# A change to a kernel

A Trainium2 kernel in raw Bass. Each change is traced through the code before it is run; then its result is given, and at the end why.

## The inputs

The reference program's inputs, by name, type and shape:

~~~text
L0_attn_x: float32 [4, 2048, 256]
L0_attn_W_in: float32 [256, 264]
L0_attn_b_in: float32 [264]
L0_attn_W_g: float32 [264, 8]
L0_attn_b_g: float32 [8]
L0_attn_W_out: float32 [264, 256]
L0_attn_b_out: float32 [256]
L0_ffn_wg: float32 [32, 256]
L0_ffn_w1: float32 [32, 256, 256]
L0_ffn_w2: float32 [32, 256, 256]
L0_ffn_w3: float32 [32, 256, 256]
L0_ffn_sw1: float32 [256, 256]
L0_ffn_sw2: float32 [256, 256]
L0_ffn_sw3: float32 [256, 256]
~~~

## The kernel

This version passes the check below. Parts that the changes do not touch are left out, as marked.

~~~python
import concourse.bass as bass
from concourse import mybir
from contextlib import ExitStack
F32 = mybir.dt.float32
F32R = mybir.dt.float32r
BF16 = mybir.dt.bfloat16
I32 = mybir.dt.int32
U32 = mybir.dt.uint32
ALU = mybir.AluOpType
ACT = mybir.ActivationFunctionType
X = mybir.AxisListType.X
P = 128
D = 256
KD = D // P
B, S = 4, 2048
N = B * S
TILES = N // P
GT = 4
GN = GT * P
GROUPS = N // GN
SD = 8
E = 32
EG = 8
KEEP_GROUPS = 4
K = 4
CAP = int(1.25 * N * K / E)
PAIR = 2 * P
PAIRS = CAP // PAIR - 1
# ... lines 29 to 35 stand in the diff
FAR = 65536.0
CHUNK = 2
CHUNKS = TILES // CHUNK
SLOTS = 4
POOL_ADDS = range(13, CHUNKS - 1, 2)
A_PAIRS = N // PAIR
LEAD = 3
# ... lines 43 to 47 left out
ALL_SCATTERED = 16 + SCATTERS * (GROUPS // SLOTS)
AHEAD = 3
NORM_STEPS = 4
ROUTE_STEPS = 32
def build(nc, x, w_in, b_in, w_g, b_g, w_out, b_out, wg, w1, w2, w3, sw1, sw2, sw3, out):
    ctx = ExitStack()
    with ctx:
# ... lines 55 to 66 left out
        w_hl = [sb(f"w_hl{n}", [P, 6, KD, D], F32R) for n in range(2)]
        raw = sb("raw", [P, 3, KD * D])
        rows = [sb(f"rows{n}", [P, GT, ROW]) for n in range(SLOTS)]
# ... lines 70 to 76 left out
        before = sb("before", [P, P], BF16)
# ... lines 78 to 83 left out
        gate_bias = sb("gate_bias", [SD, 1])
        b_in_state = sb("b_in_state", [SD, 1])
        stats = sb("stats", [P, GT, 6])
        mean_var = sb("mean_var", [P, SLOTS * GT, 2])
        sd = sb("sd", [P, SLOTS * GT])
        rstd = sb("rstd", [P, SLOTS * GT])
        shift = sb("shift", [P, SLOTS * GT])
# ... lines 91 to 110 left out
        with ExitStack() as first_phase:
# ... lines 112 to 116 left out
            wch = sb_first("wch", [P, KD, D])
            wcl = sb_first("wcl", [P, KD, D])
            wo = sb_first("wo", [P, D])
            state_hl = sb_first("state_hl", [P, GN])
            seen_two = sb_first("seen_two", [P, GROUPS, 2], BF16)
# ... lines 122 to 125 left out
        landed = sb("landed", [1, 2 * AHEAD * SLOTS], I32)
        y_idx = sb("y_idx", [P, PAIRS + 1, 2], U32)
        y_more = [sb(f"y_more{n}", [P, 2 * D]) for n in range(PAIRS)]
        gate, omg, states = raw[0:SD, 0, 0:PAIR], raw[0:SD, 1, 0:PAIR], raw[0:SD, 2, :]
        norm_scratch = [raw[:, 0, PAIR + n * SLOTS * GT:PAIR + (n + 1) * SLOTS * GT] for n in range(3)]
# ... lines 131 to 133 left out
        needed = ex[0:1, :, :].rearrange("p t e -> p (t e)")[:, 0:2 * AHEAD * GROUPS]
        needed_sum = dest_top[0:1, :, :].rearrange("p t e -> p (t e)")[:, 0:2 * AHEAD * SLOTS]
# ... lines 136 to 138 left out
        zero_first = w_hl[0][:, 5, :, :].rearrange("p k c -> p (k c)")[:, 0:ROW].bitcast(F32)
# ... lines 140 to 147 left out
        s_win = carve(P, KD * (D + SD)).rearrange("p (k c) -> p k c", k=KD)
        s_wout = carve(P, KD * D).rearrange("p (k c) -> p k c", k=KD)
        s_wout8 = carve(SD, D)
        s_wg = carve(P, KD * SD).rearrange("p (k c) -> p k c", k=KD)
        s_wg8 = carve(SD, SD)
        s_wr = carve(E, D)
        s_bin = carve(P, KD)
        s_bg = carve(SD, 1)
        s_bout = carve(1, D)
        s_wint = carve(P, KD * D).rearrange("p (k c) -> p k c", k=KD)
        s_wint8 = carve(SD, D)
        s_one = carve(1, 1)
        bias_low = carve(1, D)
        s_norm = [carve(P, SLOTS * GT) for _ in range(3)]
        xt, pb = bank("xt"), bank("pb")
        h1, h3, yb, gb = bank("h1"), bank("h3"), bank("yb"), bank("gb")
        ls = [bank("ls0"), bank("ls1")]
        banks = [xt, pb, h1, h3, yb, gb] + ls
        def x_high(p):
            r = (p + 2) % 4
            return xh[:, :, r * PAIR:r * PAIR + PAIR] if r < 2 else w_hl[0][:, 2 * r - 4, :, :]
        def x_low(p):
            r = (p + 2) % 4
            return xl[:, :, r * PAIR:r * PAIR + PAIR] if r < 2 else w_hl[0][:, 2 * r - 3, :, :]
        def state_tile(p):
            r = (p + 2) % 4
# ... lines 174 to 182 stand in the diff
        def bank_tiles(c):
            return banks[c % len(banks)][:, :].rearrange("p (t c) -> p t c", t=CHUNK)
        folded = pb[:, D:D + KD * SD]
        bias_row = h1[0:1, D:2 * D]
        pos = pb[:, 0:GT * E].rearrange("p (t e) -> p t e", t=GT)
        cnt, cnt_two = pb[:, 0:E], pb[:, E:E + 2 * (GROUPS - 1)]
        x_half = sem("x_half")
        x_loaded = [sem(f"x_loaded{n}") for n in range(SLOTS)]
# ... lines 191 to 194 left out
        bias_moved = sem("bias_moved")
        consts_ready = sem("consts_ready")
        fills_ready = sem("fills_ready")
        dve_consts = sem("dve_consts")
        bias_low_ready = sem("bias_low_ready")
        setup_pe = sem("setup_pe")
        setup_act = sem("setup_act")
# ... lines 202 to 208 left out
        xn_ready = sem("xn_ready")
# ... lines 210 to 212 left out
        xl_ready = sem("xl_ready")
        gb_ready = sem("gb_ready")
        tanh_ready = sem("tanh_ready")
        omg_ready = sem("omg_ready")
        gate_ready = sem("gate_ready")
        gated_in = sem("gated_in")
# ... lines 219 to 223 left out
        h3_ready = sem("h3_ready")
# ... lines 225 to 231 left out
        lt_ready = sem("lt_ready")
        lg_ready = sem("lg_ready")
        lg_taken = sem("lg_taken")
        ls_ready = sem("ls_ready")
# ... lines 236 to 244 left out
        scattered = [sem(f"scattered{n}") for n in range(SLOTS)]
# ... lines 246 to 249 left out
        raw_loaded = [sem(f"raw_loaded{n}") for n in range(3)]
        wh_ready = sem("wh_ready")
        wl_ready = sem("wl_ready")
# ... lines 253 to 266 left out
        def weight_view(w):
            return w.rearrange("(k p) n -> p k n", p=P)
# ... lines 269 to 287 left out
        def norm_chunk(g):
            return next(n for n, groups in enumerate(NORM_CHUNKS) if g in groups)
# ... lines 290 to 351 left out
        def _(sp):
            def load_x(g):
                if g >= SLOTS:
                    sp.wait_ge(x_loaded[g % SLOTS], 16 * (g // SLOTS))
                sp.dma_start(x_all[:, GT * g:GT * g + GT, :],
                             x_flat[GN * g:GN * g + GN, :].rearrange("(t p) c -> p t c", p=P)
                             ).then_inc(x_loaded[g % SLOTS], 16)
            def load_x_half(sm, tiles):
                sp.dma_start(x_all[:, tiles, :], x_flat[tiles.start * P:tiles.stop * P, :]
                             .rearrange("(t p) c -> p t c", p=P)).then_inc(sm, 16)
            load_x_half(x_half, slice(0, 2))
            load_x_half(x_loaded[0], slice(2, 4))
# ... lines 364 to 374 stand in the diff
                sp.wait_ge(z_ready, 2 * q + 2)
                sp.dma_start(y_dram[bass.ds(q * PAIR, PAIR), :].rearrange("(t p) c -> p t c", p=P),
                             yw[:, :, :]).then_inc(z_stored, 16)
            with sp.Fori(0, A_PAIRS - 2) as q:
                store_z(q)
            def load_raw(e, n):
                sp.wait_ge(wh_ready, 3 * e + 1 + n)
                sp.wait_ge(wl_ready, 3 * e + 1 + n)
                sp.dma_start(raw_view(n), (w1, w3, w2)[n][bass.ds(e, 1), :, :].rearrange("a (k p) n -> p (a k) n", p=P)
                             ).then_inc(raw_loaded[n], 16)
# ... lines 385 to 396 left out
            sp.wait_ge(state_low, A_PAIRS)
            sp.wait_ge(state_high2, A_PAIRS)
            sp.wait_ge(dispatch_ready, GROUPS)
# ... lines 400 to 403 left out
            sp.reg_mov(transposed, A_PAIRS)
            def rows_landed(e, j):
                first = (e * AHEAD + j) * SLOTS
                return [sp.value_load(landed[0:1, first + n:first + n + 1], min_val=16 + SCATTERS * (n == 0),
                                      max_val=ALL_SCATTERED) for n in range(SLOTS)]
            def load_rows(e, j, buf, free=True, zeros_too=False, by_group=False, values=None):
# ... lines 410 to 413 left out
                if by_group:
                    values = values or rows_landed(e, j)
                    for n in range(SLOTS):
# ... lines 417 to 426 left out
            def section(e, ahead):
                fifth = is_fifth(e)
                def next_first(buf):
                    if ahead:
# ... lines 431 to 448 left out
            sp.wait_ge(fills_ready, FILLS)
# ... lines 450 to 489 left out
            for c in range(CHUNKS):
                if c in POOL_ADDS:
                    sp.wait_ge(out_ready_pool, POOL_ADDS.index(c) + 1)
# ... lines 493 to 498 left out
        def _(pool):
# ... lines 500 to 511 left out
            high_states = w_hl[0][:, 4, :, :].rearrange("p k c -> p (k c)").bitcast(F32)
            pool.wait_ge(consts_ready, 9)
            fills = [0]
            def fill(to, value):
                fills[0] += 1
                pool.memset(to, value).then_inc(fills_ready, 1)
                pool.wait_ge(fills_ready, fills[0])
# ... lines 519 to 524 left out
            assert fills[0] == FILLS
            slot_bound = pool.to_reg(E * STRIDE - 1)
            token_bound = pool.to_reg(N - 1)
            def hold(sm, value):
                pool.wait_ge(sm, value)
                pool.sem_inc(held, 1)
# ... lines 531 to 536 stand in the diff
                for t in range(GT):
                    if t == 1 and g > 0:
                        hold(actl_ready, 2 * (2 * g))
                    elif t == 2 and g > 0:
                        hold(h3_ready, 2 * g + 1)
                    elif t == 3 and g > 0:
# ... lines 543 to 548 left out
            pool.wait_ge(z_stored, 16 * A_PAIRS)
# ... lines 550 to 595 left out
            hold(xh_ready, count.now() + (A_PAIRS + 1))
            hold(xl_ready, count.now() + (A_PAIRS + 1))
# ... lines 598 to 605 left out
        def _(pe):
# ... lines 607 to 619 left out
            def fold_gates():
                pe.wait_ge(small_loaded, 96)
                pe.wait_ge(dve_consts, DVE_CONSTS)
                pe.wait_ge(setup_act, 1)
# ... lines 624 to 629 left out
                for j in range(KD):
                    mm(gb[0:SD, 0:1], s_wg[:, j, :], s_bin[:, j:j + 1], start=(j == 0), stop=False)
                mm(gb[0:SD, 0:1], s_wg8, b_in_state[:, :], start=False, stop=True).then_inc(setup_pe, 1)
            def fold_states():
                pe.wait_ge(setup_loaded, 32)
                for m in range(KD):
                    for j in range(KD):
                        last = mm(ls[0][:, m * D:m * D + D], s_wint[:, j, m * P:m * P + P], s_wout[:, j, :],
                                  start=(j == 0), stop=(j == KD - 1))
                last.then_inc(setup_pe, 1)
                for j in range(KD):
                    mm(bias_row, s_bin[:, j:j + 1], s_wout[:, j, :], start=(j == 0), stop=False)
                mm(bias_row, s_one, s_bout, start=False, stop=True).then_inc(setup_pe, 1)
            def transposes(rows_t):
                for k in range(KD):
                    for t in range(2):
                        last = nc.tensor.transpose(xt[:, k * PAIR + t * P:k * PAIR + t * P + P],
                                                   rows_t[:, t, k * P:k * P + P], ident[:, :])
                last.then_inc(xt_ready, 1)
            def up(p, wts, high_of, low_of, between=None):
                pe.wait_ge(xh_ready, p + 1)
                pe.wait_ge(xl_ready, p + 1)
                for n, (dst, taken, made) in enumerate(((h1, silu_ready, h1_ready), (h3, act_ready, h3_ready))):
# ... lines 653 to 665 left out
            def down(p, wts, taken):
# ... lines 667 to 671 left out
                for t in range(2):
                    for k in range(KD):
                        c = k * PAIR + t * P
                        dst = yb[:, t * D:t * D + D]
# ... lines 676 to 689 left out
                    ins = mm(pos[:, t, :], ones[0:1, :], first_row[:, :], start=False, stop=True)
                ins.then_inc(pos_ready, 1)
            def s_inputs(p):
# ... lines 693 to 699 stand in the diff
                    if p > 0:
                        pe.wait_ge(ls_taken, 2 * p - 1 + t)
                    cols = slice(t * P, t * P + P)
                    for k in range(KD):
                        mm(dst[:, 0:D], high[:, k, cols], wch[:, k, :], start=(k == 0), stop=False)
                        mm(dst[:, 0:D], high[:, k, cols], wcl[:, k, :], start=False, stop=False)
                        mm(dst[:, 0:D], low[:, k, cols], wch[:, k, :], start=False, stop=False)
            def add_states(p):
                pe.wait_ge(state_high2, p + 1)
                pe.wait_ge(state_low, p + 1)
                for t in range(2):
                    mm(ls[t][:, 0:D], state_tile(p)[:, t * P:t * P + P], wo[:, :], start=False, stop=True
                       ).then_inc(ls_ready, 1)
            def transpose_tokens(p):
                if p < 2:
                    pe.wait_ge(xn_ready, p + 1)
                    pe.wait_ge(xn_ready_dve, p + 1)
                else:
                    pe.wait_ge(xn_ready, 2 * p)
# ... lines 719 to 734 stand in the diff
                    mm(dst, wgh[:, k, :], high[:, k, :], start=(k == 0), stop=False)
                    mm(dst, wgl[:, k, :], high[:, k, :], start=False, stop=False)
                    ins = mm(dst, wgh[:, k, :], low[:, k, :], start=False, stop=(k == KD - 1))
                ins.then_inc(gb_ready, 1)
            def logit_transposes(p):
                pe.wait_ge(lt_ready, p + 1)
# ... lines 741 to 744 left out
            def count_rows():
                pe.wait_ge(seen_ready, GROUPS + 1)
                mm(cnt, ones[:, :], seen[:, :], start=True, stop=True)
                mm(cnt_two, ones[:, :], seen_two[:, 1:GROUPS, :].rearrange("p g e -> p (g e)"),
# ... lines 749 to 752 left out
            pe.wait_ge(setup_act, GATES_ACT)
# ... lines 754 to 756 left out
            gate_inputs(1)
            logit_transposes(1)
            fold_states()
# ... lines 760 to 790 stand in the diff
            def look_ahead(q, buf, fills):
                pe.wait_ge(row_loaded[buf], fills * 16)
                pe.wait_ge(xh_ready, q + A_PAIRS)
                pe.wait_ge(xl_ready, q + A_PAIRS)
                transposes(row_in[buf])
            def down_before(q, wts):
                down(q + (A_PAIRS - 1), wts, [(y_ready, q * 2)])
# ... lines 798 to 800 left out
            down(A_PAIRS - 1, w_hl[1], [(z_ready, 2 * A_PAIRS - 2)])
            pe.wait_ge(z_ready, 2 * A_PAIRS)
            def pair(w_slot, next_buf, next_fill, w_before):
                q = count.now()
                cols = bass.ds((q % 2) * PAIR, PAIR)
                up(q + A_PAIRS, w_hl[w_slot], lambda k: xh[:, k, cols], lambda k: xl[:, k, cols],
                   lambda: look_ahead(q + 1, next_buf, next_fill))
                if w_before is not None:
                    down_before(q, w_hl[w_before])
# ... lines 810 to 812 left out
            def splits_ready(e):
                pe.wait_ge(wh_ready, e * 3 + 6)
                pe.wait_ge(wl_ready, e * 3 + 6)
# ... lines 816 to 836 left out
            down_before(count.now(), w_hl[1])
        @block.scalar
        def _(sc):
            av = nc.scalar.activation
            n_setup = [0]
            def done(ins):
                n_setup[0] += 1
                ins.then_inc(setup_act, 1)
            sc.dma_start(s_wg, w_g[0:D, :].rearrange("(k p) c -> p k c", p=P)).then_inc(small_loaded, 16)
            sc.dma_start(s_wg8, w_g[D:D + SD, :]).then_inc(small_loaded, 16)
            sc.dma_start(s_bin, b_in[0:D].rearrange("(k p) -> p k", p=P),
                           allow_slow_non_contiguous=True).then_inc(small_loaded, 16)
            sc.dma_start(b_in_state[:, :], b_in[D:D + SD].rearrange("(p a) -> p a", a=1)).then_inc(small_loaded, 16)
            sc.dma_start(s_bg, b_g.rearrange("(p a) -> p a", a=1)).then_inc(small_loaded, 16)
            sc.dma_start(s_bout, b_out.rearrange("(a p) -> a p", a=1)).then_inc(small_loaded, 16)
            def norm_sd(chunk):
                sc.wait_ge(var_ready, chunk + 1)
                cols = norm_cols(chunk)
                av(sd[:, cols], sd[:, cols], ACT.Sqrt).then_inc(sd_ready, 1)
            def normalise(g, tiles):
                slot = g % SLOTS
                sc.wait_ge(norm_ready, norm_chunk(g) + 1)
                if g >= SLOTS:
                    sc.wait_ge(scattered[slot], g // SLOTS * SCATTERS + 16)
                for t in tiles:
                    c = norm_column(g) + t
                    av(rows[slot][:, t, 0:D], x_all[:, g * GT + t, :], ACT.Identity, bias=shift[:, c:c + 1],
                       scale=rstd[:, c:c + 1]).then_inc(xn_ready, 1)
            def split_high(wts, loads, matrices=range(3)):
                for n in matrices:
                    sc.wait_ge(raw_loaded[n], loads)
                    av(wts[:, 2 * n, :, :], raw_view(n), ACT.Copy).then_inc(wh_ready, 1)
            def split_shared():
                for n in range(3):
                    sc.wait_ge(raw_loaded[n], 16)
                    av(w_hl[1][:, 2 * n, :, :], shared_raw(n), ACT.Copy).then_inc(wh_ready, 1)
            def exps(g):
                sc.wait_ge(centred, g + 1)
                av(ex[:, :, :], ex[:, :, :], ACT.Exp).then_inc(exp_ready, 1)
            def take_s(p):
                for t in range(2):
                    sc.wait_ge(ls_ready, 2 * p + t + 1)
                    av(s_all[:, 2 * p + t, :], ls[t][:, 0:D], ACT.Copy).then_inc(ls_taken, 1)
            def take_logits_t(p):
# ... lines 881 to 883 left out
                av(logits_t[:, :], gate_bank(p)[LOGIT_ROW:GATE_COLS, 0:PAIR], ACT.Copy).then_inc(lt_ready, 1)
            def take_logits(p):
# ... lines 886 to 889 left out
                av(logits[:, 2 * i:2 * i + 2, :], logit_bank(p).rearrange("p (t e) -> p t e", t=2), ACT.Copy
                   ).then_inc(lg_taken, 1)
            def xhigh(p, to, wait=None):
                sc.wait_ge(xt_ready, p + 1)
                if wait is not None:
                    sc.wait_ge(*wait)
                av(to, xt[:, :].rearrange("p (k t) -> p k t", k=KD), ACT.Copy).then_inc(xh_ready, 1)
# ... lines 897 to 906 left out
            def take_z(p):
# ... lines 908 to 910 left out
                av(yw[:, :, :].rearrange("p t c -> p (t c)"), yb[:, :], ACT.Copy).then_inc(z_ready, 2)
            def gates(p):
                sc.wait_ge(gb_ready, p + 1)
                if p > 0:
                    sc.wait_ge(states_ready, p)
                av(gate, gate_bank(p)[0:SD, 0:PAIR], ACT.Tanh, bias=gate_bias[:, :], scale=0.5).then_inc(tanh_ready, 1)
                sc.wait_ge(tanh_ready, p + 1)
                av(omg, gate, ACT.Copy, bias=0.5, scale=-0.5).then_inc(omg_ready, 1)
                sc.wait_ge(omg_ready, p + 1)
                av(gate, gate, ACT.Copy, bias=0.5, scale=0.5).then_inc(gate_ready, 1)
            def states_high(p):
                sc.wait_ge(states_ready, p + 1)
                if p > 3:
                    sc.wait_ge(ls_ready, 2 * p - 6)
                to = state_tile(p)
                av(to[0:SD, :], states[:, region(p % 2)], ACT.Copy).then_inc(state_high, 1)
                av(to[64:64 + SD, :], states[:, region(p % 2)], ACT.Copy).then_inc(state_high2, 1)
            sc.wait_ge(dve_consts, 1)
            av(warm[:, :], s_one, ACT.Sqrt)
            norm_sd(0)
            sc.wait_ge(setup_pe, 1)
            done(av(s_wint, h3[:, :].rearrange("p (j c) -> p j c", j=KD), ACT.Copy))
            sc.wait_ge(dve_consts, DVE_CONSTS)
            normalise(0, (0, 2))
            sc.wait_ge(setup_pe, 2)
# ... lines 936 to 956 stand in the diff
            done(av(wo[0:SD, :], s_wout8, ACT.Copy))
            done(av(wo[32:32 + SD, :], s_wout8, ACT.Copy))
# ... lines 959 to 1002 stand in the diff
            sc.wait_ge(counts_ready, 3)
            count.load_flags()
            xhigh(A_PAIRS, xh[:, :, region(0)], (h3_ready, A_PAIRS - 1))
            def pair(splits=(), w_next=None, loads=None, after_down=False, slot=0):
                q = count.now()
                p = q + A_PAIRS
                silu(p)
                xhigh(p + 1, xh[:, :, bass.ds(((q + 1) % 2) * PAIR, PAIR)], (h3_ready, p))
# ... lines 1011 to 1013 left out
                if splits:
                    split_high(w_hl[w_next], loads, splits)
# ... lines 1016 to 1040 left out
        def _(ve):
# ... lines 1042 to 1047 left out
            const(v.memset(wo[:, :].bitcast(F32), 0.0))
# ... lines 1049 to 1054 left out
            assert n_const[0] == DVE_CONSTS
# ... lines 1056 to 1060 left out
            def statistics(g):
                ve.wait_ge(*((x_loaded[g % SLOTS], g // SLOTS * 16 + 16) if g > 0 else (x_half, 16)))
                if g > 0:
                    ve.wait_ge(mean_ready, g * GT)
                for t in range(GT):
                    if g == 0 and t == 2:
                        ve.wait_ge(x_loaded[0], 16)
                    v.bn_stats(stats[:, t, :], x_all[:, g * GT + t, :]).then_inc(stats_ready, 1)
                settled(stats_ready, g * GT + GT, 1)
                for t in range(GT):
                    v.bn_aggr(mean_var[:, norm_column(g) + t, :], stats[:, t, :]).then_inc(mean_ready, 1)
            def variances(chunk):
                cols = norm_cols(chunk)
                ve.wait_ge(mean_ready, (NORM_CHUNKS[chunk][-1] + 1) * GT)
                v.tensor_scalar(sd[:, cols], mean_var[:, cols, 1], EPS_LN, None, ALU.add).then_inc(var_ready, 1)
# ... lines 1076 to 1078 left out
            def norm_prepare(chunk):
                half_var, rstd0, newton = s_norm if chunk < 3 else norm_scratch
                cols, done = norm_cols(chunk), chunk * NORM_STEPS
                ve.wait_ge(sd_ready, chunk + 1)
                v.tensor_scalar(half_var[:, cols], mean_var[:, cols, 1], -0.5, -0.5 * EPS_LN, ALU.mult, ALU.add)
                norm_link(v.reciprocal(rstd0[:, cols], sd[:, cols]), done + 1)
                norm_link(v.tensor_tensor(newton[:, cols], rstd0[:, cols], rstd0[:, cols], ALU.mult), done + 2)
                v.tensor_tensor(newton[:, cols], newton[:, cols], half_var[:, cols], ALU.mult).then_inc(norm_step, 1)
            def norm_finish(chunk):
                half_var, rstd0, newton = s_norm if chunk < 3 else norm_scratch
# ... lines 1089 to 1095 stand in the diff
                                       ).then_inc(norm_ready, 1)
            statistics(0)
            variances(0)
            n_setup = [0]
            def done(ins):
                n_setup[0] += 1
                ins.then_inc(setup_dve, 1)
            def split_low(wts, splits, matrices=range(3)):
# ... lines 1104 to 1114 stand in the diff
                if wait is not None:
                    ve.wait_ge(*wait)
                v.tensor_tensor(low, xt[:, :].rearrange("p (k t) -> p k t", k=KD), high.bitcast(F32), ALU.subtract
                                ).then_inc(xl_ready, 1)
            def gate_act(p):
                ve.wait_ge(h3_ready, p + 1)
                ve.wait_ge(silu_ready, p + 1)
                v.tensor_tensor(act[:, :], act[:, :], h3[:, :], ALU.mult).then_inc(act_ready, 1)
            def act_low(p):
                ve.wait_ge(acth_ready, 2 * p + 2)
                v.tensor_tensor(actl[:, :], act[:, :], acth[:, :].bitcast(F32), ALU.subtract).then_inc(actl_ready, 2)
            def recurrence(p):
                i = p % 2
                ve.wait_ge(gate_ready, p + 1)
                v.scalar_tensor_tensor(omg, gate_bank(p)[32:32 + SD, 0:PAIR], b_in_state[:, :], omg, ALU.add, ALU.mult
                                       ).then_inc(gated_in, 1)
                if p > 0:
                    ve.wait_ge(states_ready, p)
                    if p > 1:
                        ve.wait_ge(state_high2, p - 1)
                ve.wait_ge(gated_in, p + 1)
                last = GN - 1 if i == 0 else PAIR - 1
                v.tensor_tensor_scan(states[:, region(i)], gate, omg,
                                     0.0 if p % (2 * SLOTS) == 0 else states[:, last:last + 1],
                                     ALU.mult, ALU.add).then_inc(states_ready, 1)
            def states_low(p):
                ve.wait_ge(state_high, p + 1)
                to = state_tile(p)
                v.tensor_tensor(to[32:32 + SD, :], states[:, region(p % 2)], to[0:SD, :].bitcast(F32), ALU.subtract
                                ).then_inc(state_low, 1)
# ... lines 1145 to 1154 left out
            def route_centre(g):
                assert step[0] in (0, ROUTE_STEPS), step[0]
                step[0] = 0
                ve.wait_ge(lg_taken, 2 * g + 2)
                route_link(g, v.reduce_max(top[:, :], logits[:, :, :], X))
                v.tensor_tensor(ex[:, :, :], logits[:, :, :], over(top[:, :].unsqueeze(2), [P, GT, E]), ALU.subtract
# ... lines 1161 to 1185 left out
            def route_chosen(g):
                settled(route_step, g * ROUTE_STEPS + step[0])
                for t in range(GT):
                    v.max(e_top[:, t, 0:8], masked[:, t, 0:E]).then_inc(route_step, 1)
                step[0] += GT
                mark_best(g, e_marked, masked, e_top)
                v.tensor_scalar(chosen[:, :, :], e_marked[:, :, 0:E], MARK, None, ALU.is_ge).then_inc(chosen_ready, 1)
            def route_weights(g, slot):
                ve.wait_ge(chosen_ready, g + 1)
                route_link(g, v.tensor_tensor(sel[:, :, :], ex[:, :, :], chosen[:, :, :], ALU.mult))
                route_link(g, v.reduce_sum(sel_sum[:, :], sel[:, :, :], X))
                route_link(g, v.scalar_tensor_tensor(sel_sum[:, :], total[:, :], EPS_W, sel_sum[:, :], ALU.mult, ALU.add))
                route_link(g, v.reciprocal(sel_sum[:, :], sel_sum[:, :]))
                v.tensor_tensor(rows[slot][:, :, WCOL:ROW], sel[:, :, :],
                                over(sel_sum[:, :].unsqueeze(2), [P, GT, E]), ALU.mult).then_inc(route_step, 1)
                step[0] += 1
            def route_place(g):
                ve.wait_ge(pos_ready, g + 1)
                route_link(g, v.tensor_tensor(dest[:, :, :], pos, over(row_limit[:, :].unsqueeze(1), [P, GT, E]),
                                              ALU.is_ge))
                v.scalar_tensor_tensor(dest[:, :, :], dest[:, :, :], FAR, pos, ALU.mult, ALU.add).then_inc(pos_taken, 1)
                with nc.allow_low_precision(reason="small whole numbers"):
                    route_unlinked(g, v.reduce_sum(seen_new[:, :], chosen[:, :, :].rearrange("p t e -> p e t"), X))
                ve.wait_ge(pos_taken, g + 1)
                route_unlinked(g, v.scalar_tensor_tensor(dest[:, :, :], dest[:, :, :], 1.0, chosen[:, :, :],
                                                         ALU.add, ALU.mult))
            def route_send(g, slot):
                settled(route_step, g * ROUTE_STEPS + step[0])
                for t in range(GT):
                    v.max(dest_top[:, t, :], dest[:, t, :]).then_inc(route_step, 1)
                step[0] += GT
                ve.wait_ge(route_step, g * ROUTE_STEPS + step[0])
                v.tensor_scalar(dest_idx[slot][:, :, :], dest_top[:, :, 0:K], -1.0, None, ALU.add
                                ).then_inc(dispatch_ready, 1)
                if g < GROUPS - 1:
                    v.tensor_tensor(seen_two[:, g + 1, :], seen_two[:, g, :], seen_new[:, 0:2], ALU.add)
                v.tensor_tensor(seen[:, :], seen[:, :], seen_new[:, :], ALU.add).then_inc(seen_ready, 1)
                assert step[0] == ROUTE_STEPS, step[0]
            def count_rows():
# ... lines 1225 to 1231 left out
                for j in range(AHEAD):
                    dst = needed.rearrange("p (e j g) -> p j e g", e=2, j=AHEAD)[:, j, :, 1:GROUPS]
                    count_link(v.tensor_scalar(dst, cnt_two[0:1, :].rearrange("p (g e) -> p e g", e=2),
                                               float(PAIR * (j + 1)), None, ALU.is_lt))
                count_link(v.reduce_sum(needed_sum.rearrange("p (j n) -> p j n", n=SLOTS),
                                        needed.rearrange("p (j m n) -> p j n m", m=GROUPS // SLOTS, n=SLOTS), X))
# ... lines 1238 to 1258 left out
            norm_prepare(0)
            norm_finish(0)
# ... lines 1261 to 1263 left out
            done(v.tensor_copy(s_wint8, pb[0:SD, 0:D]))
            ve.wait_ge(setup_act, 3)
            done(v.tensor_tensor(wgl[:, :, LOGIT_ROW:GATE_COLS], h1[:, 0:KD * E].rearrange("p (k e) -> p k e", k=KD),
                                 wgh[:, :, LOGIT_ROW:GATE_COLS].bitcast(F32), ALU.subtract))
            done(v.tensor_tensor(wgl[:, :, 32:40], s_win[:, :, D:D + SD], wgh[:, :, 32:40].bitcast(F32), ALU.subtract))
            xlow(0, x_high(0), x_low(0))
            statistics(1)
            variances(1)
            ve.wait_ge(setup_pe, 3)
            done(v.tensor_scalar(gate_bias[:, :], gb[0:SD, 0:1], s_bg, 0.5, ALU.add, ALU.mult))
            ve.wait_ge(setup_act, GATES_ACT)
# ... lines 1275 to 1360 stand in the diff
            ve.wait_ge(row_loaded[3], 16)
            split_low(w_hl[0], 4, (2,))
            ve.wait_ge(scattered[1], ALL_SCATTERED)
# ... lines 1364 to 1371 left out
            def take_y_before(q, e, buf, uses):
                ve.wait_ge(down_ready, q + A_PAIRS)
                if not is_zero(uses):
                    ve.wait_ge(added[buf], uses)
                for t in range(2):
                    m = meta[:, bass.ds((q + 3) % 4, 1), t, :].rearrange("p a c -> p (a c)")
                    v.tensor_copy(y_idx[:, buf, t:t + 1], m[:, 0:1])
                    v.tensor_scalar(y_out[buf][:, t, :], yb[:, t * D:t * D + D], m[:, bass.ds(e + 1, 1)], None,
                                    ALU.mult).then_inc(y_ready, 1)
            ve.wait_ge(z_stored, 16 * A_PAIRS)
# ... lines 1382 to 1385 left out
            xlow(A_PAIRS, xh[:, :, region(0)], xl[:, :, region(0)], (h3_ready, A_PAIRS - 1))
            def pair(next_buf, next_fill, before, splits=(), w_next=None, split=None, after_down=False, slot=0):
                q = count.now()
                p = q + A_PAIRS
                take_meta(q + 1, next_buf, next_fill)
                cols = bass.ds(((q + 1) % 2) * PAIR, PAIR)
                xlow(p + 1, xh[:, :, cols], xl[:, :, cols], (h3_ready, p))
                gate_act(p)
                act_low(p)
# ... lines 1395 to 1398 left out
                if splits:
                    split_low(w_hl[w_next], split, splits)
                count.next(slot)
            def head_pair(body, **more):
                pair(body.next_buf, body.next_fill,
                     None if body.prev_e is None else (body.prev_e, body.y_buf, body.y_uses), **more)
# ... lines 1405 to 1435 left out
GATES_ACT, SETUP_ACT = 4, 8
GATES_DVE, SETUP_DVE = 5, 7
DVE_CONSTS = 9
FILLS = 7
# ... lines 1440 to 1455 left out
~~~

## The check

Each version is built for the chip and then run in the instruction-level simulator with its race detector on. The run must end, and the outputs must be finite and agree with the reference within bounds. A version can fail by a data race, a semaphore race, a deadlock, NaN or inf, wrong values, a read of memory that it has not written, or a refusal by the build. The simulator fills memory that was never written with NaN and refuses most reads of bytes that still belong to an earlier tile.

## Change 1, to the kernel above

~~~diff
--- before.py
+++ after.py
@@ -29,7 +29,7 @@
 STRIDE = CAP + PAIR
 LOGIT_ROW = 64
 GATE_COLS = LOGIT_ROW + E
-NORM_CHUNKS = ((0,), (1,), (2, 3), (4, 5, 6, 7), (8, 9, 10, 11), (12, 13, 14, 15))
+NORM_CHUNKS = ((0,), (1,), (2, 3), (4, 5), (6, 7), (8, 9, 10, 11), (12, 13, 14, 15))
 ROW = D + 1 + E
 TOK = D
 WCOL = D + 1
@@ -174,9 +174,9 @@
             flat = state_hl[:, :] if r < 2 else w_hl[0][:, 4, :, :].rearrange("p k c -> p (k c)")
             return flat[:, r % 2 * PAIR:r % 2 * PAIR + PAIR]
         def gate_bank(p):
-            return yb if p == 1 else gb
+            return (gb, yb, h3)[p] if p < LEAD else gb
         def logit_bank(p):
-            return ls[1][:, p * 2 * E:(p + 1) * 2 * E] if p < 2 else xt[:, 0:2 * E]
+            return ls[1][:, p * 2 * E:(p + 1) * 2 * E] if p < LEAD else xt[:, 0:2 * E]
         def shared_raw(n):
             flat = rows[2 + n // 2][:, :, :].rearrange("p t c -> p (t c)")
             return flat[:, n % 2 * KD * D:(n % 2 + 1) * KD * D].rearrange("p (k c) -> p k c", k=KD)
@@ -364,11 +364,11 @@
             sp.dma_start(s_win, w_in.rearrange("(k p) c -> p k c", p=P)).then_inc(win_loaded, 16)
             sp.dma_start(s_wr, wg).then_inc(wr_loaded, 16)
             load_x(1)
+            for n, w in enumerate((sw1, sw3, sw2)):
+                sp.dma_start(shared_raw(n), weight_view(w)).then_inc(raw_loaded[n], 16)
             sp.dma_start(s_wout, w_out[0:D, :].rearrange("(k p) c -> p k c", p=P)).then_inc(setup_loaded, 16)
             sp.dma_start(s_wout8, w_out[D:D + SD, :]).then_inc(setup_loaded, 16)
             load_x(2)
-            for n, w in enumerate((sw1, sw3, sw2)):
-                sp.dma_start(shared_raw(n), weight_view(w)).then_inc(raw_loaded[n], 16)
             for g in range(3, GROUPS):
                 load_x(g)
             def store_z(q):
@@ -531,6 +531,10 @@
             for n in range(SLOTS):
                 pool.dma_start(primer[0:1, :], wg[n:n + 1, 0:1]).then_inc(scattered[n], 16)
                 pool.wait_ge(scattered[n], 16)
+            for n in range(3):
+                pool.wait_ge(wh_ready, n + 1)
+                nc.gpsimd.tensor_tensor(w_hl[1][:, 2 * n + 1, :, :], shared_raw(n),
+                                        w_hl[1][:, 2 * n, :, :].bitcast(F32), ALU.subtract).then_inc(wl_ready, 1)
             for g in range(GROUPS):
                 slot = g % SLOTS
                 hold(dispatch_ready, g + 1)
@@ -693,7 +697,7 @@
                 if p == 0:
                     pe.wait_ge(setup_act, SETUP_ACT)
                     pe.wait_ge(setup_dve, SETUP_DVE)
-                    pe.wait_ge(lg_taken, 2)
+                    pe.wait_ge(lg_taken, LEAD)
                 high, low = x_high(p), x_low(p)
                 for t in range(2):
                     dst = ls[t]
@@ -719,16 +723,17 @@
                 if p > 0:
                     pe.wait_ge(xh_ready, p)
                     pe.wait_ge(xl_ready, p)
-                if p > 2:
+                if p > LEAD:
                     pe.wait_ge(lg_taken, p)
                 transposes(rows[p // 2 % SLOTS][:, p % 2 * 2:p % 2 * 2 + 2, :])
             def gate_inputs(p):
                 pe.wait_ge(xh_ready, p + 1)
                 pe.wait_ge(xl_ready, p + 1)
-                if p > 1:
-                    pe.wait_ge(tanh_ready, p if p > 2 else 1)
-                    pe.wait_ge(gated_in, p if p > 2 else 1)
-                    pe.wait_ge(lt_ready, p if p > 2 else 1)
+                if p >= LEAD:
+                    used = p if p > LEAD else 1
+                    pe.wait_ge(tanh_ready, used)
+                    pe.wait_ge(gated_in, used)
+                    pe.wait_ge(lt_ready, used)
                 high, low = x_high(p), x_low(p)
                 dst = gate_bank(p)[0:GATE_COLS, 0:PAIR]
                 for k in range(KD):
@@ -760,31 +765,36 @@
             transpose_tokens(2)
             positions(0)
             gate_inputs(2)
-            s_inputs(0)
+            transpose_tokens(3)
             logit_transposes(2)
             pe.wait_ge(wh_ready, 3)
             pe.wait_ge(wl_ready, 3)
             for p in range(A_PAIRS):
                 ahead = p + LEAD
-                if ahead < A_PAIRS:
-                    transpose_tokens(ahead)
-                if p == 0:
-                    pe.wait_ge(bias_moved, 16)
-                    pe.wait_ge(fills_ready, FILLS)
-                add_states(p)
                 def meanwhile():
                     if ahead < A_PAIRS:
                         gate_inputs(ahead)
+                    if p == 0:
+                        s_inputs(0)
+                        pe.wait_ge(bias_moved, 16)
+                        pe.wait_ge(fills_ready, FILLS)
+                    add_states(p)
                     if p > 0:
                         down(p - 1, w_hl[1], [(z_ready, 2 * p - 2)])
                     if ahead < A_PAIRS:
                         logit_transposes(ahead)
+                    if p == 0:
+                        pe.wait_ge(tanh_ready, LEAD)
+                        pe.wait_ge(gated_in, LEAD)
+                        pe.wait_ge(lt_ready, LEAD)
                     if p % 2 == 1 and p // 2 + 1 < GROUPS:
                         positions(p // 2 + 1)
                     if p == A_PAIRS - 2:
                         count_rows()
                 high, low = x_high(p), x_low(p)
                 up(p, w_hl[1], lambda k: high[:, k, :], lambda k: low[:, k, :], meanwhile)
+                if ahead + 1 < A_PAIRS:
+                    transpose_tokens(ahead + 1)
                 if p + 1 < A_PAIRS:
                     s_inputs(p + 1)
             count = PairCounter(pe, "pe")
@@ -936,21 +946,22 @@
             done(av(wgh[:, :, LOGIT_ROW:GATE_COLS], h1[:, 0:KD * E].rearrange("p (k e) -> p k e", k=KD), ACT.Copy))
             done(av(wgh[:, :, 32:40], s_win[:, :, D:D + SD], ACT.Copy))
             xhigh(0, x_high(0))
+            split_shared()
             sc.wait_ge(setup_pe, 3)
             done(av(wgh[:, :, 0:SD], folded.rearrange("p (k c) -> p k c", k=KD), ACT.Copy))
             assert n_setup[0] == GATES_ACT
             xhigh(1, x_high(1))
             norm_sd(1)
+            normalise(1, (0,))
             take_logits_t(0)
-            gates(0)
+            normalise(1, (1,))
             take_logits(0)
             take_logits_t(1)
             take_logits(1)
-            sc.wait_ge(fills_ready, FILLS)
             exps(0)
-            normalise(1, range(2))
-            states_high(0)
-            gates(1)
+            xhigh(2, x_high(2))
+            normalise(1, (2, 3))
+            gates(0)
             sc.wait_ge(setup_pe, 4)
             done(av(wch[:, :, :], ls[0][:, :].rearrange("p (k c) -> p k c", k=KD), ACT.Copy))
             sc.wait_ge(setup_loaded, 32)
@@ -959,44 +970,45 @@
             sc.wait_ge(setup_pe, 5)
             done(av(wo[96:97, :], bias_row, ACT.Copy))
             assert n_setup[0] == SETUP_ACT
-            xhigh(2, x_high(2))
-            normalise(1, range(2, 4))
-            split_shared()
+            xhigh(3, x_high(3))
+            gates(1)
             take_logits_t(2)
-            states_high(1)
-            gates(2)
+            sc.wait_ge(fills_ready, FILLS)
+            states_high(0)
             take_logits(2)
             sc.wait_ge(bias_low_ready, 1)
             sc.dma_start(wo[97:98, :].bitcast(F32), bias_low).then_inc(bias_moved, 16)
-            states_high(2)
+            gates(2)
+            states_high(1)
             norm_sd(2)
             for p in range(A_PAIRS):
                 i, ahead, g = p % 2, p + LEAD, p // 2 + 1
-                if ahead < A_PAIRS:
-                    xhigh(ahead, x_high(ahead), (h3_ready, p) if p > 0 else None)
-                take_s(p)
-                if p == A_PAIRS - 1:
-                    sc.wait_ge(h3_ready, A_PAIRS - 2)
-                    sc.wait_ge(ls_ready, 2 * (A_PAIRS - 2))
-                    split_high(w_hl[0], 32)
                 silu(p)
+                if ahead - 1 < A_PAIRS:
+                    states_high(ahead - 1)
                 if ahead < A_PAIRS:
                     take_logits_t(ahead)
+                take_s(p)
+                if ahead < A_PAIRS:
                     gates(ahead)
                     take_logits(ahead)
-                if i == 0 and g < GROUPS:
-                    exps(g)
-                    if g in (2, 6, 10):
-                        norm_sd(norm_chunk(g + 2))
-                if ahead < A_PAIRS:
-                    states_high(ahead)
                 if g < GROUPS - 1:
                     if p == 0:
                         sc.wait_ge(wl_ready, 3)
                     normalise(g + 1, range(2 * i, 2 * i + 2))
+                if i == 0 and g < GROUPS:
+                    exps(g)
+                if p in (3, 6, 10, 18):
+                    norm_sd((3, 6, 10, 18).index(p) + 3)
+                if ahead + 1 < A_PAIRS:
+                    xhigh(ahead + 1, x_high(ahead + 1), (h3_ready, p + 1))
                 if p > 0:
                     take_z(p - 1)
                 act_high(p)
+                if p == A_PAIRS - 2:
+                    sc.wait_ge(h3_ready, A_PAIRS - 2)
+                    sc.wait_ge(ls_ready, 2 * (A_PAIRS - 2))
+                    split_high(w_hl[0], 32)
             take_z(A_PAIRS - 1)
             av(warm[:, :], iota_f[0:1, 0:1], ACT.Silu)
             count = PairCounter(sc, "act")
@@ -1089,7 +1101,7 @@
                 cols, done = norm_cols(chunk), chunk * NORM_STEPS
                 ve.wait_ge(norm_step, done + 3)
                 if chunk > 2:
-                    ve.wait_ge(xn_ready, NORM_CHUNKS[chunk][0] * GT - 2)
+                    ve.wait_ge(xn_ready, (NORM_CHUNKS[chunk][-1] - SLOTS + 1) * GT - 2)
                 norm_link(v.scalar_tensor_tensor(rstd[:, cols], newton[:, cols], 1.5, rstd0[:, cols], ALU.add, ALU.mult),
                           done + 4)
                 v.scalar_tensor_tensor(shift[:, cols], mean_var[:, cols, 0], -1.0, rstd[:, cols], ALU.mult, ALU.mult
@@ -1104,11 +1116,6 @@
                 for n in matrices:
                     ve.wait_ge(wh_ready, splits + n)
                     v.tensor_tensor(wts[:, 2 * n + 1, :, :], raw_view(n), wts[:, 2 * n, :, :].bitcast(F32),
-                                    ALU.subtract).then_inc(wl_ready, 1)
-            def split_low_shared():
-                for n in range(3):
-                    ve.wait_ge(wh_ready, n + 1)
-                    v.tensor_tensor(w_hl[1][:, 2 * n + 1, :, :], shared_raw(n), w_hl[1][:, 2 * n, :, :].bitcast(F32),
                                     ALU.subtract).then_inc(wl_ready, 1)
             def xlow(p, high, low, wait=None):
                 ve.wait_ge(xh_ready, p + 1)
@@ -1275,86 +1282,84 @@
             done(v.tensor_tensor(wgl[:, :, 0:SD], folded.rearrange("p (k c) -> p k c", k=KD),
                                  wgh[:, :, 0:SD].bitcast(F32), ALU.subtract))
             assert n_setup[0] == GATES_DVE
-            xlow(1, x_high(1), x_low(1))
             norm_prepare(1)
             norm_finish(1)
+            xlow(1, x_high(1), x_low(1))
+            statistics(2)
             route_centre(0)
-            recurrence(0)
             route_groups(0, 0)
             route_experts(0)
+            route_chosen(0)
+            route_weights(0, 0)
+            route_place(0)
+            route_send(0, 0)
+            xlow(2, x_high(2), x_low(2))
+            recurrence(0)
+            ve.wait_ge(setup_act, SETUP_ACT)
+            v.tensor_tensor(bias_low.bitcast(F32R), bias_row, wo[96:97, :].bitcast(F32), ALU.subtract
+                            ).then_inc(bias_low_ready, 1)
+            done(v.tensor_tensor(wcl[:, :, :], ls[0][:, :].rearrange("p (k c) -> p k c", k=KD),
+                                 wch[:, :, :].bitcast(F32), ALU.subtract))
+            xlow(3, x_high(3), x_low(3))
+            recurrence(1)
+            done(v.tensor_tensor(wo[64:64 + SD, :], s_wout8, wo[0:SD, :].bitcast(F32), ALU.subtract))
+            assert n_setup[0] == SETUP_DVE
             ve.wait_ge(fills_ready, FILLS)
             states_low(0)
-            route_chosen(0)
-            route_weights(0, 0)
-            recurrence(1)
-            route_place(0)
-            route_send(0, 0)
-            ve.wait_ge(setup_act, SETUP_ACT)
-            done(v.tensor_tensor(wcl[:, :, :], ls[0][:, :].rearrange("p (k c) -> p k c", k=KD),
-                                 wch[:, :, :].bitcast(F32), ALU.subtract))
-            done(v.tensor_tensor(wo[64:64 + SD, :], s_wout8, wo[0:SD, :].bitcast(F32), ALU.subtract))
-            assert n_setup[0] == SETUP_DVE
-            xlow(2, x_high(2), x_low(2))
-            v.tensor_tensor(bias_low.bitcast(F32R), bias_row, wo[96:97, :].bitcast(F32), ALU.subtract
-                            ).then_inc(bias_low_ready, 1)
-            split_low_shared()
-            states_low(1)
-            statistics(2)
-            recurrence(2)
             statistics(3)
             variances(2)
-            states_low(2)
+            recurrence(2)
+            states_low(1)
             norm_prepare(2)
             norm_finish(2)
             for p in range(A_PAIRS):
                 i, ahead, g = p % 2, p + LEAD, p // 2 + 1
                 slot = g % SLOTS
                 more, routed = ahead < A_PAIRS, g < GROUPS
-                if i == 0 and g in (3, 7, 11):
-                    norm_finish(norm_chunk(g + 1))
-                if more:
-                    xlow(ahead, x_high(ahead), x_low(ahead), (h3_ready, p) if p > 0 else None)
+                if p in (12, 20):
+                    norm_finish(p // 8 + 4)
                 if i == 0:
                     if routed:
                         route_centre(g)
                     if more:
                         recurrence(ahead)
                     gate_act(p)
-                    if more:
-                        states_low(ahead)
+                    if ahead + 1 < A_PAIRS:
+                        xlow(ahead + 1, x_high(ahead + 1), x_low(ahead + 1), (h3_ready, p + 1))
                     if routed:
                         route_groups(g, slot)
+                    act_low(p)
+                    if routed:
                         route_experts(g)
-                    act_low(p)
-                    if g == 1:
-                        statistics(4)
-                        statistics(5)
-                    elif g in (5, 9):
-                        statistics(g + 5)
+                    if ahead - 1 < A_PAIRS:
+                        states_low(ahead - 1)
                 else:
                     if routed:
                         route_chosen(g)
-                        route_weights(g, slot)
                     if more:
                         recurrence(ahead)
                     if routed:
+                        route_weights(g, slot)
+                    gate_act(p)
+                    if routed:
                         route_place(g)
+                    if ahead + 1 < A_PAIRS:
+                        xlow(ahead + 1, x_high(ahead + 1), x_low(ahead + 1), (h3_ready, p + 1))
+                    if routed:
                         route_send(g, slot)
-                    gate_act(p)
-                    if more:
-                        states_low(ahead)
                     act_low(p)
-                    if g == 1:
-                        statistics(6)
-                        statistics(7)
-                    elif g in (3, 4, 7, 8):
-                        statistics(g + 5)
-                    elif g in (5, 9):
-                        statistics(g + 6)
-                    if g in (1, 5, 9):
-                        variances(norm_chunk(g + 3))
-                    if g in (2, 6, 10):
-                        norm_prepare(norm_chunk(g + 2))
+                    if ahead - 1 < A_PAIRS:
+                        states_low(ahead - 1)
+                if p in (1, 2, 4, 5):
+                    statistics((1, 2, 4, 5).index(p) + 4)
+                elif p in (6, 7, 8, 9, 14, 15, 16, 17):
+                    statistics((6, 7, 8, 9, 14, 15, 16, 17).index(p) + 8)
+                if p in (2, 5, 9, 17):
+                    variances((2, 5, 9, 17).index(p) + 3)
+                elif p in (3, 6, 10, 18):
+                    norm_prepare((3, 6, 10, 18).index(p) + 3)
+                if p in (3, 7):
+                    norm_finish(p // 4 + 3)
                 if p == A_PAIRS - 2:
                     count_rows()
                     split_low(w_hl[0], 4, range(2))
~~~

### Trace

1. The hunks in order.
 - `NORM_CHUNKS` splits (4,5,6,7) into (4,5) and (6,7).
 - `gate_bank(2)` becomes `h3`; `logit_bank(2)` becomes `ls[1]` columns 128 to 191.
 - SP loads the shared weights before `s_wout`.
 - Pool takes the three low splits into `w_hl[1]` (`wl_ready`).
 - PE: `lg_taken` wait becomes LEAD; `transpose_tokens(3)` moves up; `s_inputs(0)`, `bias_moved`, `fills_ready` and `add_states` move into `meanwhile`; waits for LEAD gates appear there.
 - ACT: `split_shared`, normalise, gates, state and xhigh steps reordered.
 - DVE: `norm_finish` wait altered, `split_low_shared` removed, `bias_low` moved before `wcl`, loop reordered, statistics respread.

2. Norm chunks. Does the new wait protect `rstd` and `shift`? ACT normalises tiles 0 and 2 of group 0, so `xn_ready` after group g is 4(g+1)-2. Chunk 3 ends at group 5: (5-4+1)*4-2 = 6, which is groups 0 and 1 finished, the owners of those columns. Chunk 4: 14, groups 0 to 3. Chunk 5: 30, groups 0 to 7. Chunk 6: 46. Each matches.

3. Norm schedule. Statistics 4 and 5 run at p=1,2, `variances(3)` at p=2, ACT `norm_sd(3)` at p=3 before `act_high(3)`, then `norm_prepare(3)` and `norm_finish(3)` after DVE's `act_low(3)`. `normalise(4)` is at p=4. Chunk 4: variances p=5, prepare p=6, finish p=7, `normalise(6)` at p=8. Chunk 5: finish at top of p=12, `normalise(8)` at p=12, needing `xn_ready` 30, reached at p=11. Chunk 6 finishes at p=20, used at p=20. No cycle.

4. Logits in `ls[1]`. Does PE write the bank while ACT reads it? `logit_transposes(2)` waits `lt_ready` 3; ACT issues `take_logits_t(2)` after `take_logits(1)`, and the Trainium skill states the ScalarE queue is strict FIFO. The same holds for `logit_transposes(1)`. `s_inputs(0)` writes `ls[1]` after `lg_taken` 3, that is after `take_logits(2)`. Closed.

5. `xt`. `transpose_tokens(3)` waits `xh_ready` 3 and `xl_ready` 3; logits 2 no longer sit in `xt`, so the relaxed `p > LEAD` is right. `logit_transposes(3)` writes `xt` after `gate_inputs(3)` waited for 4 of both. `transpose_tokens(4)` waits `lg_taken` 4.

6. Where does `between` run in `up`? Its line is left out, but ACT at p=0 issues `silu(0)` before `take_logits_t(3)`, while `logit_transposes(3)` inside `meanwhile` waits `lt_ready` 4. A `meanwhile` placed before the h1 matmuls could not finish, because silu needs h1. So the design is h1 matmuls, then `meanwhile`, then h3. With that, `h3` as gate bank 2 is safe: `tanh_ready`, `gated_in` and `lt_ready` of 3 are awaited before h3 is written by `up(0)`.

7. Deadlock at p=0: `gate_inputs(3)` needs `xl_ready` 4, DVE's `xlow(3)`, whose predecessors are `recurrence(0)`, `setup_act` 8 and the setup writes. `s_inputs(0)` needs `lg_taken` 3, given by ACT before its loop. `add_states(0)` needs `state_high2` 1 and `state_low` 1, both before the loops. `gated_in` 3 and `states_ready` 3 come from `recurrence(2)`, needing `gates(2)` and `state_high2` 1. `take_s(0)` follows `add_states(0)`. `logit_transposes(3)` then gets `lt_ready` 4. It closes.

8. The removed waits. Before the change PE ran `s_inputs(0)` (`setup_act` 8, `setup_dve` 7) and `pe.wait_ge(bias_moved, 16)` ahead of `up(0)`. Now `up(0)` writes h1 before all of these. Who still reads h1? `bias_row = h1[0:1, D:2 * D]`, written by `fold_states`. Readers: ACT `av(wo[96:97, :], bias_row, ACT.Copy)` and DVE `v.tensor_tensor(bias_low..., bias_row, wo[96:97, :]..., ALU.subtract)`. The h1 product covers KD*PAIR = 512 columns, the whole 2 KiB bank, so columns 256 to 511 of partition 0 overlap.

9. Is the ACT read ordered before `up(0)`? PE's last `lt_ready` 3 comes from `take_logits_t(2)`, later on ACT than the `wo[96:97]` copy. Closed by FIFO.

10. Is the DVE read ordered? DVE order: `xlow(2)`, `recurrence(0)`, wait `setup_act` 8, `bias_low`, `wcl`, `xlow(3)`, `recurrence(1)`. Among PE's printed waits ahead of the h1 matmuls:
 - `xh_ready` 3 and `xl_ready` 3 (`xlow(2)`, before `bias_low`);
 - `positions(0)`, fed by group 0 routing, all before `bias_low`;
 - `lt_ready` 3 from ACT, whose latest DVE dependence is `gates(1)` waiting `states_ready` 1, which is `recurrence(0)`, again before `bias_low`;
 - `wh_ready` 3 from ACT;
 - `wl_ready` 3, now from Pool, which waits only for `wh_ready` there.
 Previously `wl_ready` came from DVE after `bias_low`, which was another ordering edge; moving the split to Pool removed it too. So no printed edge reaches PE from `bias_low`. `setup_dve` 7 and `bias_moved` 16 stand in `meanwhile`, after the h1 write.

11. Could an omitted line close it? Lines 653 to 665 in `up` are left out; the named `taken` for h1 is `silu_ready`, which ACT raises and which says nothing of DVE at p=0. The old code needed no further wait there. By time, `bias_low` is probably finished first, since ACT has three gate operations, a logit copy, and PE transposes to go after `recurrence(0)`, but a time margin is not a semaphore. The Trainium skill adds that TensorE and VectorE on one bank and quadrant at once is a collision.

12. The Pool split. The operands are SBUF only, so no PSUM rule is broken. The shared raws sit in `rows[2]` and `rows[3]`; `normalise(2, ...)` at p=0 waits `wl_ready` 3 first. Group 3 follows on the same queue. `raw_loaded` is waited at 16. Closed.

13. Setup areas: `s_norm` is still used by `norm_finish(2)`, and where `carve` places it is left out, so its distance from what `take_s` writes cannot be settled.

14. Weighing. Semaphore counts, chunk columns and the p=0 ordering hold. The h1 write of `up(0)` against DVE's `bias_low` read of `bias_row` has lost both its edges, `wl_ready` from DVE and the early `bias_moved`. An ordering-based detector would report it whatever the timing. The forecast is a data race on h1, with the unseen part of `up` as the remaining doubt.

Verdict before the run: it fails with a data race (chance of passing: 27 in 100).

### Result

The version failed with a data race.

~~~text
PsumBankConflict: PSUM bank conflict (core 0): PE WRITE(h1) and the earlier DVE READ(h1) both use PSUM bank 2, partitions 0-31, and nothing orders them: the earlier instruction is DVE instruction #109 and engine PE is only synchronized with DVE instructions through #108.
Prior Instruction I-10462 : DVE TensorTensor wait:S[setup_act]>=8 out=[dt.float32r@s_all_set+2604:[[16384, 1], [1, 256]]] in=[dt.float32@h1_set+256:[[512, 1], [1, 256]], dt.float32@wo_set+24576:[[256, 1], [1, 256]]] op=AluOpType.subtract  update:S[bias_low_ready]++1
Current Instruction I-2366 :  PE Matmult wait:S[xl_ready]>=1 out=[dt.float32@h1_set:[[512, 128], [1, 256]]] in=[dt.float32r@w_hl0_set:[[3072, 128], [1, 256]], dt.float32r@w_hl1_set:[[3072, 128], [1, 128]]] start_tensor_calc=True stop_tensor_calc=False tile_size=(128, 128) tile_position=(0, 0) 
~~~

## Trying a fix

Step 10 of the trace found it: DVE instruction #109 is the `bias_low` subtract, reading h1 from column 256 on partition 0; PE, synchronized only through #108, starts `up(0)` into that bank. The repair orders PE behind `bias_low_ready`, which that subtract increments, before the loop's first write.

~~~diff
--- before.py
+++ after.py
@@ -770,4 +770,5 @@
             pe.wait_ge(wh_ready, 3)
             pe.wait_ge(wl_ready, 3)
+            pe.wait_ge(bias_low_ready, 1)
             for p in range(A_PAIRS):
                 ahead = p + LEAD
~~~

The count reaches 1 only when the DVE read is complete, so every write of `up(0)` follows it. The subtract needs `setup_act` 8, group 0 routing and `recurrence(0)`, all fed by PE work issued before the new wait, so no cycle closes. ACT waits for the same count, and no second increment is printed. What remains is a second fault hidden by the first, in the left-out lines or the reordered loop; passing is the likelier outcome. Chance of passing: 72 in 100.

The patched version passed the check.

The run confirms that the added wait on `bias_low_ready` closes the reported conflict and that the patched version passes the simulator's check; it was not run on a chip. The patch cures the fault with one edge from the reading instruction. It gives up only the freedom of `up(0)` and the PE work queued behind it to start before the subtract is complete; the moves into `meanwhile` and the Pool split stay. The pass tests the hunks together and proves none alone.

## Why change 1 failed

The deciding rule is in the PSUM page of the Trainium skill: two engines in one bank and quadrant must be ordered, whichever columns they touch.

In the passing kernel two edges protected the read. DVE ran `split_low_shared()` after the `bias_low` subtract, so PE's `pe.wait_ge(wl_ready, 3)` covered it. `pe.wait_ge(bias_moved, 16)` also stood before `up(0)`.

On a chip an overlap would raise PSUM_COLLISION and could corrupt the read, and a late read would get the product instead of the bias; how often the timing meets is not run.

The trace in hindsight. Steps 8 to 10 decided it: the two lost edges, and PE's latest DVE knowledge at `recurrence(0)`.

Step 8's 512-column overlap holds for the whole product; the named matmul itself writes only columns 0 to 255, so the bank rule cited in step 11 is what catches it.

Steps 6 and 11 rested on left-out lines of `up`. The first result settles that no unseen wait there orders the read. Step 11's timing margin was a guess and is not settled. Step 13's doubt about `s_norm` is not reported, and the patched version passed without a change there.

To carry over. When work moves to another engine or a wait moves later, list every earlier access that the old semaphore covered by queue order, reads and writes alike. Then check that the next access by another engine to the same PSUM bank and quadrant is still ordered after it, directly or through other waits.
